# A change to a kernel

A Trainium2 kernel in raw Bass. Each change is traced through the code before it is run; then its result is given, and at the end why.

## The inputs

From the reference program:

~~~python
kernel_name = 'mk_gnn_preln_d2_gnn_r64_57b8d2'
~~~

The reference program's inputs, by name, type and shape:

~~~text
x: float32 [100000, 64]
src: int32 [25000]
dst: int32 [25000]
edge_attr_32: float32 [25000, 32]
L0_gnn_W_conv: float32 [64, 64]
L0_gnn_b_conv: float32 [64]
L0_gnn_W_res: float32 [64, 64]
L0_gnn_b_res: float32 [64]
L0_gnn_gamma: float32 [64]
L0_gnn_beta: float32 [64]
L1_gnn_W_m1: float32 [160, 80]
L1_gnn_b_m1: float32 [80]
L1_gnn_W_m2: float32 [80, 64]
L1_gnn_b_m2: float32 [64]
L1_gnn_W_c1: float32 [128, 96]
L1_gnn_b_c1: float32 [96]
L1_gnn_W_c2: float32 [96, 64]
L1_gnn_b_c2: float32 [64]
~~~

## The kernel

This version passes the check below. Parts that the changes do not touch are left out, as marked.

~~~python
from contextlib import ExitStack
import concourse.bass as bass
from concourse import mybir
F32 = mybir.dt.float32
BF16 = mybir.dt.bfloat16
I32 = mybir.dt.int32
ALU = mybir.AluOpType
ACT = mybir.ActivationFunctionType
AX = mybir.AxisListType.X
P = 128
D = 64
DE = 32
EJ = 4
EW = EJ * D
ER = 2 * EJ
EC = ER * D
EG = P * EJ
R = 16
RD = R * D
K = RD // P
STEP = P * R
HALF = 512
# ... lines 23 to 33 left out
XB = 8
STASH = 9
class Stage:
    def __init__(self, sem, incs=1):
        self.sem, self.incs = sem, incs
    def after(self, step, k=None):
        return step * self.incs + (self.incs if k is None else k)
    def part(self, eng, step, k):
        if step >= 0:
            eng.wait_ge(self.sem, step * self.incs + k)
    def done(self, eng, step):
        self.part(eng, step, self.incs)
class Slots:
    def __init__(self, sems, incs=16):
        self.sems, self.incs = sems, incs
    def of(self, step):
        return self.sems[step % len(self.sems)]
    def after(self, step):
        return (step // len(self.sems) + 1) * self.incs
    def done(self, eng, step):
        if step >= 0:
            eng.wait_ge(self.of(step), self.after(step))
# ... lines 56 to 58 left out
def program(nc, t, out):
# ... lines 60 to 62 left out
    NS = N // STEP
# ... lines 64 to 67 left out
    S = NS + 1
    G = NG + 1
    PAIRS = NS // 2 + 1
    H1, H2 = 80, 96
    with ExitStack() as ctx:
        def sb(name, shape, dt=F32):
            return ctx.enter_context(nc.sbuf_tensor(name, shape, dt))
        def pb(name):
            return ctx.enter_context(nc.psum_tensor(name, [P, 2 * HALF], F32))
        def sem(name):
            return ctx.enter_context(nc.semaphore(name))
        def stage(name, incs=1):
            return Stage(sem(name), incs)
# ... lines 81 to 83 left out
        r_rows = nc.dram_tensor("r_rows", (S, P, RD), F32).ap()
        edge_x = nc.dram_tensor("edge_x", (G, P, EC), F32).ap()
        edge_r = nc.dram_tensor("edge_r", (G, P, EC), F32).ap()
        edge_agg = nc.dram_tensor("edge_agg", (G, P, EW), F32).ap()
        prev_row = nc.dram_tensor("prev_row", (E,), F32).ap()
        next_row = nc.dram_tensor("next_row", (E,), F32).ap()
        ident = sb("ident", [P, P])
        fold = sb("fold", [P, D])
# ... lines 92 to 101 stand in the diff
        for name, n in PACKED:
            at[name] = packed[:, c0:c0 + n]
            c0 += n
        wres2, wc1_node, wc1, wm2 = at["wres2"], at["wc1_node"], at["wc1"], at["wm2"][0:H1, :]
        wconv = at["wconv"][0:D + 1, :]
        wc2 = at["wc2"][0:H2, :]
# ... lines 108 to 114 stand in the diff
        src_idx, dst_idx = edge_idx[:, 0, :], edge_idx[:, 1, :]
        put_first = sb("put_first", [P, G * EJ], I32)
# ... lines 117 to 124 left out
        cT = [sb(f"cT{b}", [H2, 2, HALF]) for b in range(2)]
# ... lines 126 to 134 left out
        rsum = sb("rsum", [P, 2 * S])
        rsq = sb("rsq", [P, S])
        stat = sb("stat", [P, 6, 2 * R + 2 * ER])
        flat = gout[1]
        prev_idx = zero[:, 0:G * EJ].bitcast(I32)
# ... lines 140 to 148 stand in the diff
        esq = [esq_wide[:, q * EC:(q + 1) * EC] for q in range(2)]
        rr = [sb(f"rr{q}", [P, EC]) for q in range(6)]
        prod = sb("prod", [P, EW])
# ... lines 152 to 154 left out
        heT = [sb(f"heT{q}", [P, EG]) for q in range(2)]
        inv = [sb(f"inv{q}", [P, EJ]) for q in range(2)]
        ragg = [sb(f"ragg{q}", [P, EW]) for q in range(2)]
# ... lines 158 to 160 left out
        ga = [weighted[q][:, :, :].rearrange("p j d -> p (j d)")[:, 0:EW] for q in range(2)]
# ... lines 162 to 165 left out
        x2e = [t_[:, :] for t_ in rr[4:6]] + [hT[:, q * EG:(q + 1) * EG] for q in range(2)]
        h2e = [t_[:, q * EG:(q + 1) * EG] for t_ in xt[1:4] for q in range(2)]
        dst_x2 = [t_[:, q * EG:(q + 1) * EG] for t_ in xt[4:6] for q in range(2)]
# ... lines 169 to 177 left out
        bnw = heT[0][:, :].rearrange("p (i d) -> p i d", d=D)
        W = [pb(f"banks{i}") for i in range(4)]
        def bank(i):
            return W[i // 2][:, (i % 2) * HALF:(i % 2 + 1) * HALF]
        bank_sum = bank(3)
        s_w = sem("weights_loaded")
        s_idx = sem("edge_idx_loaded")
        s_near = sem("dst_neighbours_loaded")
        s_same = sem("same_rows_stored")
# ... lines 187 to 193 stand in the diff
        s_bnp = sem("bn_summed")
        A_x = slots("x_loaded", XS)
# ... lines 196 to 204 left out
        A_relu = stage("r_ready", 2)
# ... lines 206 to 223 left out
        E_tc = stage("edge_hT_copied")
        E_r = stage("edge_r_product")
# ... lines 226 to 231 stand in the diff
        G_p = slots("agg_scattered", 4, 16 * EJ)
        G_a = slots("edge_agg_gathered", RS, 16 * EJ)
# ... lines 234 to 251 left out
        B_fin = stage("final_row_ready", 2)
        B_st = slots("final_rows_stored", 4)
# ... lines 254 to 266 stand in the diff
        C_h = stage("edge_h2_ready")
        C_t = stage("edge_h2_transposed")
# ... lines 269 to 289 left out
        def edges_of(g):
            return P if g < NG else PT
        def pair_shape(k):
            return (P, EG) if 2 * k + 1 < G else (D, edges_of(2 * k) * EJ)
        def group_of(n):
            return G - 1 - n
# ... lines 296 to 299 left out
        def is_group(g):
            return 0 <= g < G
        def blocks(a, p):
            return a if p == P else a.rearrange("f (k n) -> f k n", n=P)[:, :, 0:p]
        def rows(a):
            return a.rearrange("p (r d) -> p r d", d=D)
        def side(a, k):
            return a.rearrange("p (j s d) -> p j s d", s=2, d=D)[:, :, k, :]
        def per_row(a, n=D):
            return a.unsqueeze(2).broadcast_to([a.shape[0], a.shape[1], n])
        def cols(a, w):
# ... lines 311 to 316 stand in the diff
        @block.sync
        def _(sp):
            def load_x(s):
                A_ctr.done(sp, s - XS)
                p = nodes_of(s)
                sp.dma_start(xt[s % XS][0:p, :], dense_rows(x, s)).then_inc(A_x.of(s), 16)
# ... lines 323 to 325 left out
            sp.dma_start(packed[:, :], t["weights"]).then_inc(s_w, 16)
# ... lines 327 to 334 left out
            def store_r(s):
                sp.wait_ge(A_relu.sem, A_relu.after(s))
# ... lines 337 to 340 left out
                sp.dma_start(o, i).then_inc(A_st.of(s), 16)
# ... lines 342 to 346 left out
            def stash_x(n0, n1):
                for n in range(n0, n1):
                    g = group_of(n)
                    p = edges_of(g)
                    sp.wait_ge(G_x.of(n), G_x.after(n))
                    sp.dma_start(edge_x[g][0:p, :], x_ring[n % RS][0:p, :]).then_inc(X_st.of(n), 16)
# ... lines 353 to 366 left out
            def load_edge_x(n):
                E_ctr.done(sp, n - 4)
                sp.wait_ge(X_st.of(n), X_st.after(n))
                g = group_of(n)
                p = edges_of(g)
                sp.dma_start(xe[n % 4][0:p, :], edge_x[g][0:p, :]).then_inc(E_x.of(n), 16)
            def load_same(to, a, g, k, p0, p1, loaded):
                c = edges_of(g) * EJ
                sp.dma_start(to[p0:p1, 0:c], a[g * EG:g * EG + c].unsqueeze(0).broadcast_to([p1 - p0, c]))\
                  .then_inc(loaded.of(k), 16)
            def load_next(n):
                E_scan.done(sp, n - 2)
                load_same(same[n % 2], next_row, group_of(n), n, 0, D + 1, E_sm)
# ... lines 380 to 387 stand in the diff
            sp.wait_ge(s_same, 32)
            for n in range(4):
                load_edge_x(n)
            store_r(S - 1)
# ... lines 392 to 406 left out
            def load_rows(s):
                if s < XS:
                    sp.wait_ge(A_ctr.sem, A_ctr.after(S - 1))
# ... lines 410 to 414 left out
                sp.dma_start(blocks(x2T[s % XB][:, :], p), blocks(xT[s], p)).then_inc(B_x.of(s), 16)
            def load_r(s):
                if s == 0:
                    sp.wait_ge(A_rsq.sem, A_rsq.after(S - 1))
                    A_st.all_done(sp, S)
                    sp.wait_ge(s_zero, 16 * S)
                B_x2.done(sp, s - 4)
                p = nodes_of(s)
                sp.dma_start(blocks(rn[s % 4][:, :], p), blocks(r_rows[s], p)).then_inc(B_r.of(s), 16)
            def store_final(s):
                B_fin.done(sp, s)
                p = nodes_of(s)
# ... lines 427 to 439 stand in the diff
                c = edges_of(g) * EJ
                q = (g % 4) * DE
                sp.dma_start(attr[q:q + DE, 0:c], eaT[:, g * EG:g * EG + c]).then_inc(C_ea.of(g), 16)
            def load_prev(n):
# ... lines 444 to 446 left out
                elif n < MS:
                    sp.wait_ge(B_x2.sem, B_x2.after(S - 3))
                load_same(mask[n % MS], prev_row, min(n, G - 1), n, 0, D, C_sm)
                load_same(mask[n % MS], prev_row, max(n - LAG, 0), n, D, P, C_sm)
            def stash_agg(g0, g1):
                for g in range(g0, g1):
                    p = edges_of(g)
                    sp.wait_ge(G_a.of(g), G_a.after(g))
                    sp.dma_start(edge_agg[g][0:p, :], agg_ring[g % RS][0:p, :]).then_inc(Y_st.of(g), 16)
# ... lines 456 to 499 left out
            B_st.all_done(sp, S)
            C_put.all_done(sp, G)
        @block.gpsimd
        def _(pool):
            A = nc.gpsimd
# ... lines 505 to 511 stand in the diff
            limit = pool.to_reg(N - 1)
# ... lines 513 to 515 left out
            def gather(to, table, idx, signal):
                A.indirect_dma_start(to, None, table[:, :], bass.IndirectOffsetOnAxis(ap=idx, axis=0),
                                     bounds_check=limit, oob_is_err=False).then_inc(signal, 16)
            def scatter(table, idx, rows_of, signal):
                A.indirect_dma_start(table[:, :], bass.IndirectOffsetOnAxis(ap=idx, axis=0), rows_of, None,
# ... lines 521 to 556 left out
            pool.wait_ge(s_zero, 16 * S)
# ... lines 558 to 566 left out
        def _(dve):
            V = nc.vector
            def inverse_sqrt(total, tmp, n_mean, eps, done, midway=None):
# ... lines 570 to 577 left out
                done(V.scalar_tensor_tensor(out=a, in0=y, scalar=64.0 / 9, in1=y, op0=ALU.mult, op1=ALU.mult))
                done(V.tensor_tensor(a, a, v, ALU.mult))
                done(V.scalar_tensor_tensor(out=a, in0=a, scalar=-10.0 / 3, in1=a, op0=ALU.add, op1=ALU.mult))
                done(V.scalar_tensor_tensor(out=y, in0=a, scalar=5.0, in1=y, op0=ALU.add, op1=ALU.mult))
            def in_stage(st, step):
                k = [0]
                def done(ins):
                    k[0] += 1
# ... lines 586 to 592 stand in the diff
                V.memset(less_mean[h * D:(h + 1) * D, (1 - h) * D:(2 - h) * D], 0.0)
            for q, value in enumerate((LN_EPS, 4.0 * LN_EPS)):
# ... lines 595 to 615 stand in the diff
                for k in range(2):
                    V.tensor_tensor(flat[0:FP, (3 + k) * FC:(4 + k) * FC], flat[0:FP, k * FC:(k + 1) * FC].bitcast(I32),
# ... lines 618 to 622 left out
                V.tensor_scalar(first[:, :], same_prev, -1.0, 1.0, ALU.mult, ALU.add).then_inc(s_v, 1)
                V.scalar_tensor_tensor(out=put_first[:, :], in0=same_prev, scalar=float(BEYOND), in1=dst_idx,
                                       op0=ALU.mult, op1=ALU.add).then_inc(s_put, 1)
                V.scalar_tensor_tensor(out=put_last[:, :], in0=same_next, scalar=float(BEYOND), in1=dst_idx,
                                       op0=ALU.mult, op1=ALU.add).then_inc(s_put, 1)
# ... lines 628 to 630 left out
            def sum_squares(total, squares, squared, step, st):
                squared.done(dve, step)
                V.tensor_reduce(total, rows(squares), AX, ALU.add).then_inc(st.sem, 1)
# ... lines 634 to 637 left out
            def polish(k, p, c0, c1):
# ... lines 639 to 645 left out
                V.tensor_tensor(a, a, v, ALU.mult).then_inc(A_inv.sem, 1)
# ... lines 647 to 696 left out
            def edge_score(n):
# ... lines 698 to 702 left out
                V.tensor_tensor(rows(prod[0:p, :]), side(t_, 0), side(t_, 1), ALU.mult).then_inc(E_sc.sem, 1)
                dve.wait_ge(E_sc.sem, E_sc.after(n, 1))
                E_exp.done(dve, n - 2)
                V.tensor_reduce(score[n % 2][0:p, :], rows(prod[0:p, :]), AX, ALU.add).then_inc(E_sc.sem, 1)
# ... lines 707 to 712 left out
            def edge_scan(n):
                c = edges_of(group_of(n)) * EJ
                dve.wait_ge(E_wt.sem, E_wt.after(n))
                dve.wait_ge(E_sm.of(n), E_sm.after(n))
# ... lines 717 to 719 left out
                V.tensor_tensor_scan(sums[n % 2][:, 0:c][:, ::-1], same[n % 2][0:D + 1, 0:c][:, ::-1],
                                     bank(4 + n % 2)[0:D + 1, 0:c][:, ::-1], carry,
                                     ALU.mult, ALU.add).then_inc(E_scan.sem, 1)
            def edge_finish(n):
# ... lines 724 to 728 left out
                here = rows(agg_of(g, p))
                V.reciprocal(i_, acc[:, :, D]).then_inc(E_f.sem, 1)
                dve.wait_ge(E_f.sem, E_f.after(n, 1))
                V.tensor_tensor(i_, i_, first[0:p, g * EJ:(g + 1) * EJ], ALU.mult).then_inc(E_f.sem, 1)
                dve.wait_ge(E_f.sem, E_f.after(n, 2))
                V.tensor_tensor(here, acc[:, :, 0:D], per_row(i_), ALU.mult).then_inc(E_f.sem, 1)
            def edge_agg_r(n):
# ... lines 736 to 745 stand in the diff
                    if is_group(n):
                        edge_center(n)
                    if is_group(n - 2):
                        edge_weight(n - 2)
                for n in (a, b):
                    if is_group(n - 4):
                        edge_finish(n - 4)
                    if is_group(n):
                        p = edges_of(group_of(n))
# ... lines 755 to 766 left out
            def link(ins):
                c[0] += 1
                ins.then_inc(s_bnd, 1)
                dve.wait_ge(s_bnd, c[0])
            dve.wait_ge(A_relu.sem, A_relu.after(S - 1))
            dve.wait_ge(A_rsq.sem, A_rsq.after(S - 1))
# ... lines 773 to 796 left out
            def add_r(s):
                p = nodes_of(s)
                here = blocks(x2T[s % XB][:, :], p)
# ... lines 800 to 817 left out
            def add_out(u):
                s, p, c = half_of(u)
                here = blocks(x2T[s % XB][:, c], p)
                dve.wait_ge(B_og.sem, u + 1)
                V.tensor_tensor(here, here, blocks(gout[s % 2][:, c], p), ALU.add).then_inc(B_g.sem, 1)
            def final_half(u):
                s, p, c = half_of(u)
                here = h2[s % 4][0:p, c]
                dve.wait_ge(B_bt.sem, u + 1)
                V.tensor_tensor(here, bank(6)[0:p, :], here, ALU.add).then_inc(B_fin.sem, 1)
# ... lines 828 to 840 left out
            for i in range(PAIRS + 1):
# ... lines 842 to 852 left out
                    sum_x2(b + 2)
                invert_pair(i + 1, lambda: each((final_half, u - 1)))
# ... lines 855 to 863 stand in the diff
                r_ = slice(0 if low else D, P if high else D)
                c_ = EG if low and high else edges_of(n if low else g) * EJ
                if low:
                    dve.wait_ge(C_ft.sem, C_ft.after(n))
                    C_x.done(dve, n - 2)
# ... lines 869 to 871 left out
                dve.wait_ge(C_sm.of(n), C_sm.after(n))
                C_sc.done(dve, n - 1)
                V.tensor_tensor_scan(scanned[n % 2][r_, 0:c_], mask[n % MS][r_, 0:c_], bank(0)[r_, 0:c_],
                                     carry[1 - n % 2][r_, :], ALU.mult, ALU.add).then_inc(C_sc.sem, 1)
                dve.wait_ge(C_sc.sem, C_sc.after(n, 1))
                V.tensor_copy(carry[n % 2][r_, :], scanned[n % 2][r_, c_ - 1:c_]).then_inc(C_sc.sem, 1)
            def sum_x2(g):
                p = edges_of(g)
                c_ = p * EJ
                here = x2e[g % 4][:, 0:c_]
                dve.wait_ge(C_r.sem, C_r.after(g))
                dve.wait_ge(C_xt.sem, C_xt.after(g))
                V.tensor_tensor(here, here, bank(1)[:, 0:c_], ALU.add).then_inc(C_x.sem, 1)
                dve.wait_ge(C_x.sem, C_x.after(g, 1))
                dve.wait_ge(C_sc.sem, C_sc.after(g, 1))
                here = x2e[g % 4][0:D, 0:c_]
                V.scalar_tensor_tensor(out=here, in0=scanned[g % 2][0:D, 0:c_], scalar=bn2[0:D, 0:1], in1=here,
                                       op0=ALU.mult, op1=ALU.add).then_inc(C_x.sem, 1)
# ... lines 890 to 893 left out
            def pair_sum(k):
                w, c_ = pair_shape(k)
                here = outT[k % 2][0:w, 0:c_]
                dve.wait_ge(C_og.sem, C_og.after(k))
                V.tensor_tensor(here, here, dst_x2[k % 4][0:w, 0:c_], ALU.add).then_inc(C_g.sem, 1)
# ... lines 899 to 906 left out
            for i in range(-3, PAIRS + 2):
# ... lines 908 to 918 left out
                if is_group(a + 2):
# ... lines 920 to 933 stand in the diff
        @block.scalar
        def _(act):
            A = nc.scalar
            act.wait_ge(s_w, 16)
            def square(s, ready, summed, st):
# ... lines 939 to 941 left out
                A.activation(sq[s % 2][0:p, :], xc4[s % 4][0:p, :], ACT.Square).then_inc(st.sem, 1)
            def seed_roots(k, p, c0, c1, last_step):
                total, v, root = (stat[0:p, q, c0:c1] for q in (1, 2, 3))
                A_ss.done(act, last_step)
                A.activation(root, total, ACT.Sqrt, bias=root_bias[0:p, 1:2], scale=4.0 / D).then_inc(A_seed.sem, 1)
                A.activation(v, total, ACT.Identity, bias=root_bias[0:p, 0:1], scale=1.0 / D).then_inc(A_seed.sem, 1)
            def copy_hT(s):
                p = nodes_of(s)
                for b in range(2):
# ... lines 951 to 953 left out
                    A.activation(blocks(hT2[s % 2][:, c], p), blocks(W[0][:, c], p), ACT.Copy).then_inc(A_ht.sem, 1)
            def relu_r(s):
# ... lines 956 to 958 left out
                for b in range(2):
                    c = slice(b * HALF, (b + 1) * HALF)
                    act.wait_ge(A_r.sem, A_r.after(s, b + 1))
                    A.activation(blocks(rT[s % 2][:, c], p), blocks(W[1][:, c], p), ACT.Relu, bias=bres2[:, :],
                                 accum_out=rsum[:, 2 * s + b:2 * s + b + 1]).then_inc(A_relu.sem, 1)
            def square_r(s):
                p = nodes_of(s)
                act.wait_ge(A_relu.sem, A_relu.after(s))
# ... lines 967 to 989 left out
            def edge_square(n, p, ready, summed, st):
                ready.done(act, n)
                summed.done(act, n - 2)
                A.activation(esq[n % 2][0:p, :], ec[n % 4][0:p, :], ACT.Square).then_inc(st.sem, 1)
            def edge_exp(n):
# ... lines 995 to 997 left out
                A.activation(weighted[n % 2][0:p, :, D], score[n % 2][0:p, :], ACT.Exp, bias=shift[0:p, :])\
                 .then_inc(E_exp.sem, 1)
            def copy_heT(n):
                p = edges_of(group_of(n))
                act.wait_ge(E_t.sem, E_t.after(n))
                E_r.done(act, n - 2)
                A.activation(blocks(heT[n % 2][:, :], p), blocks(bank(6), p), ACT.Copy).then_inc(E_tc.sem, 1)
            def relu_edges(n):
# ... lines 1006 to 1013 stand in the diff
                act.wait_ge(E_f.sem, E_f.after(n))
                E_stat.done(act, n - 2)
                A.activation(aggsq[n % 2][0:p, :], agg_of(g, p), ACT.Square).then_inc(E_asq.sem, 1)
            def square_group(n):
                if is_group(n):
                    edge_square(n, edges_of(group_of(n)), E_ctr, E_ss, E_sq)
# ... lines 1020 to 1037 left out
            def norm_r(s):
                p = nodes_of(s)
                here = blocks(rn[s % 4][:, :], p)
                act.wait_ge(B_r.of(s), B_r.after(s))
                A.activation(here, here, ACT.Identity, bias=bn2[:, 1:2], scale=bn2[:, 0:1]).then_inc(B_rb.sem, 1)
# ... lines 1043 to 1053 left out
            def gelu_c(u):
# ... lines 1055 to 1057 left out
                to = cT[u % 2]
# ... lines 1059 to 1075 left out
            for u in range(2 * S + 2):
# ... lines 1077 to 1090 left out
                    norm_r(s + 5)
                if u % 4 == 3 and is_step(s + 6):
# ... lines 1093 to 1105 stand in the diff
                C_cen.done(act, g)
                C_ss.done(act, g - 2)
                if g == 0:
                    B_st.done(act, S - 4)
                A.activation(esq[g % 2][0:p, :], bank(3 + g % 2)[0:p, :], ACT.Square).then_inc(C_sq.sem, 1)
            def keep_dst(g):
                p = edges_of(g)
                h = (g % 2) * D
                act.wait_ge(C_x.sem, C_x.after(g))
# ... lines 1115 to 1121 stand in the diff
                C_m1.done(act, g - 4)
                if g == 0:
                    act.wait_ge(B_ss.sem, B_ss.after(S - 1))
                A.activation(pairT[g % 4][:, 0:c], bank(5)[:, 0:c], ACT.Copy).then_inc(C_tc.sem, 1)
            def edge_gelu1(g):
# ... lines 1127 to 1129 left out
                A.activation(m1T[g % 2][0:H1, 0:c], bank(2)[0:H1, 0:c], ACT.Gelu, bias=bm1[:, :]).then_inc(C_g1.sem, 1)
            def edge_gelu2(g):
                c = edges_of(g) * EJ
                act.wait_ge(C_m2.sem, C_m2.after(g))
                here = bank(0)[D:P, 0:c]
                A.activation(here, here, ACT.Gelu, bias=bm2[D:P, :]).then_inc(C_g2.sem, 1)
            def place_dst(g):
                c = edges_of(g) * EJ
                act.wait_ge(C_sc.sem, C_sc.after(g + LAG))
                if is_group(g + LAG):
                    act.wait_ge(C_x.sem, C_x.after(g + LAG))
                A.activation(scanned[g % 2][0:D, 0:c], pairT[g % 4][0:D, 0:c], ACT.Copy).then_inc(C_z.sem, 1)
            def edge_gelu_c(g):
# ... lines 1143 to 1145 left out
                if g == 0:
                    act.wait_ge(B_x2.sem, B_x2.after(S - 1))
# ... lines 1148 to 1155 left out
            for i in range(-2, PAIRS + 2):
# ... lines 1157 to 1163 left out
                for do, g in ((copy_edge, b), (edge_gelu2, q), (place_dst, p), (keep_dst, a + 2), (square_edges, a + 2),
                              (edge_gelu_c, p), (norm_edges, b + 4), (place_dst, q), (square_edges, b + 2),
                              (keep_dst, b + 2), (edge_gelu1, a), (edge_gelu_c, q)):
                    if is_group(g):
                        do(g)
        @block.tensor
        def _(pe):
# ... lines 1171 to 1178 stand in the diff
                    c = (4 * b + i) * P
                    ins = T.transpose(to[:, c:c + p], xc4[s % 4][0:p, c:c + P], ident[0:p, 0:p])
                ins.then_inc(st.sem, 1)
            def r_product(s, b):
# ... lines 1183 to 1185 left out
                A_relu.part(pe, s - 1, b + 1)
                T.matmul(blocks(W[1][:, c], p), wres2[:, :], blocks(hT2[s % 2][:, c], p), start=True, stop=True)\
                 .then_inc(A_r.sem, 1)
            for i in range(PAIRS):
                pair = [s for s in (2 * i, 2 * i + 1) if is_step(s)]
                for s in pair:
                    pe.wait_ge(A_h.sem, A_h.after(s))
                    for b in range(2):
                        A_ht.part(pe, s - 1, b + 1)
                        transpose_h(s, b, W[0], A_t)
# ... lines 1196 to 1202 stand in the diff
                E_scan.done(pe, n - 2)
                for j in range(EJ):
                    ins = T.transpose(bank(4 + n % 2)[0:D + 1, j * p:(j + 1) * p], weighted[n % 2][0:p, j, :],
                                      ident[0:p, 0:p])
                ins.then_inc(E_wt.sem, 1)
            def conv_product(n):
                p = edges_of(group_of(n))
                pe.wait_ge(E_scan.sem, E_scan.after(n))
                E_f.part(pe, n - 2, 3)
                if n < 2:
                    pe.wait_ge(A_ht.sem, A_ht.after(S - 1))
                for j in range(EJ):
                    ins = T.matmul(bank(n % 2)[0:p, j * (D + 1):(j + 1) * (D + 1)], sums[n % 2][:, j * p:(j + 1) * p],
                                   wconv[:, :], start=(j == 0), stop=(j == EJ - 1))
                ins.then_inc(E_acc.sem, 1)
            def transpose_edges(n):
                p = edges_of(group_of(n))
                pe.wait_ge(E_h.sem, E_h.after(n))
                E_tc.done(pe, n - 1)
                for j in range(EJ):
                    ins = T.transpose(bank(6)[:, j * P:j * P + p], ec[n % 4][0:p, j * P:(j + 1) * P], ident[0:p, 0:p])
                ins.then_inc(E_t.sem, 1)
            def edge_r_product(n):
# ... lines 1226 to 1235 stand in the diff
                pe.wait_ge(E_f.sem, E_f.after(n))
                pe.wait_ge(E_ra.sem, E_ra.after(n))
                if n == 0:
                    pe.wait_ge(A_relu.sem, A_relu.after(S - 1))
                T.matmul(bank_sum[:, 0:EW], ones[0:p, :], agg_of(g, p), start=(n == 0), stop=False)
                T.matmul(bank_sum[:, EW:2 * EW], twos[0:p, :], ragg[n % 2][0:p, :], start=False, stop=False)
                pe.wait_ge(E_asq.sem, E_asq.after(n))
                T.matmul(bank_sum[:, EW:2 * EW], ones[0:p, :], aggsq[n % 2][0:p, :], start=False, stop=(n == G - 1))\
# ... lines 1244 to 1249 stand in the diff
                if is_group(a):
                    transpose_edges(a)
# ... lines 1252 to 1265 left out
            T.matmul(bank(4)[:, 0:P], ones[:, :], bnz[:, :, :].rearrange("p a d -> p (a d)"),
                     start=True, stop=True).then_inc(s_bnp, 1)
            def center_x2(u):
                s, b = u // 2, u % 2
                p = nodes_of(s)
# ... lines 1271 to 1277 stand in the diff
                    ins = T.matmul(W[s % 2][0:p, c:c + P], x2T[s % XB][:, c:c + p], less_mean[:, :],
                                   start=(i == 0), stop=(i == 3))
                ins.then_inc(B_cen.sem, 1)
            def transpose_h2(u):
# ... lines 1282 to 1284 left out
                B_fin.part(pe, (u - 4) // 2, u % 2 + 1)
                if u == 0:
                    pe.wait_ge(s_bnd, BN_DONE)
                for i in range(4):
                    c = (4 * b + i) * P
                    ins = T.transpose(bank(6)[:, i * P:i * P + p], h2[s % 4][0:p, c:c + P], ident[0:p, 0:p])
                ins.then_inc(B_t.sem, 1)
            def c_product(u):
# ... lines 1293 to 1297 left out
                for i in range(2):
                    ins = T.matmul(blocks(bank(4 + i)[0:H2, :], p), wc1_node[i * D:i * D + D, :],
                                   blocks(hT[i * D:i * D + D, c], p), start=True, stop=True)
                ins.then_inc(B_c.sem, 1)
            def out_product(u):
# ... lines 1303 to 1306 left out
                for i in range(2):
                    ins = T.matmul(blocks(bank(7)[i * D:i * D + D, :], p), wc2[:, :], blocks(cT[u % 2][:, i, :], p),
                                   start=True, stop=True)
                ins.then_inc(B_o.sem, 1)
            def transpose_back(u):
# ... lines 1312 to 1318 left out
                for i in range(4):
                    c = (4 * b + i) * P
                    ins = T.transpose(bank(6)[0:p, i * P:(i + 1) * P], x2T[s % XB][:, c:c + p], ident[:, :])
                ins.then_inc(B_bt.sem, 1)
# ... lines 1323 to 1336 left out
                    c_product(u)
            def edge_blocks(to, source, p):
# ... lines 1339 to 1355 stand in the diff
                C_sc.part(pe, n - 1, 1)
                for j in range(EJ):
                    ins = T.transpose(bank(0)[0:D, j * p:(j + 1) * p], agg_of(n, p)[:, j * D:(j + 1) * D], ident[0:p, 0:p])
                ins.then_inc(C_ft.sem, 1)
            def center_edges(g):
                p = edges_of(g)
                to = bank(3 + g % 2)
                pe.wait_ge(C_x.sem, C_x.after(g))
                C_h.done(pe, g - 2)
                if g == 1:
                    pe.wait_ge(B_cg.sem, B_cg.after(S - 1))
                for j in range(EJ):
                    ins = T.matmul(to[0:p, j * P:(j + 1) * P], x2e[g % 4][:, j * p:(j + 1) * p], less_mean[:, :],
                                   start=(j == 0), stop=(j == EJ - 1))
                ins.then_inc(C_cen.sem, 1)
            def transpose_pair(g):
# ... lines 1372 to 1374 left out
                for j in range(EJ):
                    ins = T.transpose(bank(5)[:, j * p:(j + 1) * p], h2e[g % 6][0:p, j * P:(j + 1) * P], ident[0:p, 0:p])
                ins.then_inc(C_t.sem, 1)
            def message1(g):
                c = edges_of(g) * EJ
                k = (g % 4) * DE
                pe.wait_ge(C_ea.of(g), C_ea.after(g))
# ... lines 1382 to 1386 left out
            def message2(g):
# ... lines 1388 to 1392 left out
            def edge_c(g):
# ... lines 1394 to 1396 left out
                if g == 0:
                    pe.wait_ge(B_fin.sem, B_fin.after(S - 1))
                T.matmul(bank(6)[0:H2, 0:c], wc1[:, :], scanned[g % 2][:, 0:c], start=True, stop=True)\
                 .then_inc(C_c.sem, 1)
            def pair_out(k):
                C_fin.done(pe, 2 * k - 1)
                if k == 0:
                    pe.wait_ge(B_og.sem, B_og.after(S - 1))
                for g in range(2 * k, min(2 * k + 2, G)):
# ... lines 1406 to 1408 left out
                    ins = T.matmul(bank(7)[h:h + D, 0:c], wc2[:, :], ecT[g % 2][0:H2, 0:c], start=True, stop=True)
                ins.then_inc(C_o.sem, 1)
            def pair_back(k):
# ... lines 1412 to 1414 left out
                for j in range(EJ):
                    ins = T.transpose(bank(7)[0:p, j * P:j * P + w], outT[k % 2][0:w, j * p:(j + 1) * p], ident[0:w, 0:w])
                ins.then_inc(C_bt.sem, 1)
# ... lines 1418 to 1425 stand in the diff
                    pair_out(i - 2)
                for do, g in ((transpose_pair, b), (message2, q), (transpose_agg, b + 2), (transpose_x, b + 2),
                              (center_edges, a + 2)):
                    if is_group(g):
# ... lines 1430 to 1436 stand in the diff
FC = 200
# ... lines 1438 to 1445 stand in the diff
    for h in (slice(0, D), slice(D, P)):
        out["wres2"][h, h] = a["L0_gnn_W_res"]
        out["wc1_node"][h, :] = a["L1_gnn_W_c1"][0:D]
        out["bres2"][h, 0] = a["L0_gnn_b_res"]
        out["bc2"][h, 0] = a["L1_gnn_b_c2"]
# ... lines 1451 to 1458 left out
    for q in range(0, P, DE):
        out["wm1_edge"][q:q + DE, :] = a["L1_gnn_W_m1"][2 * D:2 * D + DE]
    out["bm1"][0:80, 0] = a["L1_gnn_b_m1"]
    out["bm2"][D:P, 0] = a["L1_gnn_b_m2"]
# ... lines 1463 to 1471 stand in the diff
    steps = -(-len(x) // STEP)
    pad = np.zeros((steps * STEP, D), np.float32)
    pad[:len(x)] = x
    pad = pad.reshape(steps, P, K, 2, D).transpose(0, 3, 4, 2, 1)
    return pad.reshape(steps, P, RD)
def edge_layout(src, dst):
    import numpy as np
    E = len(src)
    G = -(-E // EG)
# ... lines 1481 to 1512 left out
~~~

## The check

Each version is built for the chip and then run in the instruction-level simulator with its race detector on. The run must end, and the outputs must be finite and agree with the reference within bounds. A version can fail by a data race, a semaphore race, a deadlock, NaN or inf, wrong values, a read of memory that it has not written, or a refusal by the build. The simulator fills memory that was never written with NaN and refuses most reads of bytes that still belong to an earlier tile.

## Change 1, to the kernel above

~~~diff
--- before.py
+++ after.py
@@ -92,10 +92,8 @@
         less_mean = sb("less_mean", [P, P])
         ones = sb("ones", [P, P])
         twos = sb("twos", [P, P])
-        ones16 = sb("ones16", [D + 1, P], BF16)
         shift = sb("shift", [P, 1])
         root_bias = sb("root_bias", [P, 2])
-        bias16 = sb("bias16", [D + 1, 2, K, D], BF16)
         packed = sb("packed", [P, t["weights"].shape[1]])
         at = {}
         c0 = 0
@@ -108,7 +106,6 @@
         wm1, wm1_edge = at["wm1"], at["wm1_edge"]
         bres2, bm1, bm2, bc1, bc2 = at["bres2"], at["bm1"][0:H1, :], at["bm2"], at["bc1"][0:H2, :], at["bc2"]
         bn_in = at["bn_in"].rearrange("p (k d) -> p k d", k=2)
-        bias_in = at["bias_in"][0:D + 1, :].rearrange("p (k d) -> p k d", k=2)
         bn = sb("bn", [P, 2, D])
         bn2 = sb("bn2", [P, 2])
         edge_idx = sb("edge_idx", [P, 2, G * EJ], I32)
@@ -140,9 +137,6 @@
         next_idx = zero[:, G * EJ:2 * G * EJ].bitcast(I32)
         same_prev = zero[:, 2 * G * EJ:3 * G * EJ]
         same_next = zero[:, 3 * G * EJ:4 * G * EJ]
-        spare = cT[0][:, :, :].rearrange("p a n -> p (a n)")
-        bias_rest = spare[0:D + 1, 0:4 * D].rearrange("p (i b d) -> p i b d", i=2, b=2)
-        bias_part = spare[0:D + 1, 4 * D:7 * D].bitcast(BF16).rearrange("p (i b d) -> p i b d", i=3, b=2)
         agg = sb("agg", [P, G * EW])
         xe = [sb(f"xe{q}", [P, EC]) for q in range(4)]
         ec = [ec_wide[q // 2][:, (q % 2) * EC:(q % 2 + 1) * EC] for q in range(4)]
@@ -187,7 +181,6 @@
         s_c = sem("pool_constants")
         s_m = sem("vector_constants")
         s_v = sem("vector_setup")
-        s_b = sem("vector_bias_parts")
         s_put = sem("put_indices_ready")
         s_zero = sem("agg_rows_zeroed")
         s_bnd = sem("bn_vector")
@@ -226,6 +219,7 @@
         E_relu = stage("edge_r_ready")
         E_st = slots("edge_r_stored", 6)
         E_f = stage("agg_ready", 3)
+        E_rd = stage("dst_r_transposed")
         E_ra = stage("agg_times_r")
         E_asq = stage("agg_squared")
         E_stat = stage("edge_stats_added")
@@ -254,13 +248,13 @@
         C_ld = slots("edge_rows_loaded", 4, 48)
         C_ea = slots("edge_attr_loaded", 4)
         C_sm = slots("same_prev_loaded", MS, 32)
-        C_ga = stage("edge_agg_added")
-        C_rt = stage("edge_r_transposed")
+        C_ga = stage("edge_agg_added", 2)
         C_r = stage("edge_r_normed")
         C_xt = stage("edge_x_transposed")
         C_ft = stage("agg_transposed")
         C_sc = stage("filled_and_summed", 2)
         C_x = stage("edge_x2_summed", 2)
+        C_keep = stage("dst_x2_kept")
         C_cen = stage("edge_x2_centered")
         C_sq = stage("edge_x2_squared")
         C_ss = stage("edge_x2_squares_summed")
@@ -311,6 +305,10 @@
             return a.unsqueeze(1).broadcast_to([a.shape[0], w, a.shape[1]])
         def agg_of(g, p):
             return agg[0:p, g * EW:(g + 1) * EW]
+        def r_dst(n, p):
+            return bank(2)[0:p, (n % 2) * EW:(n % 2 + 1) * EW]
+        def packed_blocks(a, p):
+            return a if p == P else a[:, 0:p * EJ].rearrange("f (k n) -> f k n", n=p)
         def idx_of(a, g, j, p):
             return a[0:p, g * EJ + j:g * EJ + j + 1]
         block = ctx.enter_context(nc.Block())
@@ -380,8 +378,8 @@
             def store_edge_r(n):
                 sp.wait_ge(E_relu.sem, E_relu.after(n))
                 g = group_of(n)
-                p = edges_of(g)
-                sp.dma_start(edge_r[g][0:p, :], rr[n % 6][0:p, :]).then_inc(E_st.of(n), 16)
+                c = edges_of(g) * EJ
+                sp.dma_start(edge_r[g][:, 0:c], rr[n % 6][:, 0:c]).then_inc(E_st.of(n), 16)
             def zero_rows(s):
                 p = nodes_of(s)
                 sp.dma_start(dense_rows(agg_rows, s), zero[0:p, :]).then_inc(s_zero, 16)
@@ -427,13 +425,14 @@
                 sp.dma_start(dense_rows(out, s), h2[s % 4][0:p, :]).then_inc(B_st.of(s), 16)
             def load_edges(g):
                 C_xt.done(sp, g - 4)
+                C_r.done(sp, g - 4)
                 sp.wait_ge(Y_st.of(g), Y_st.after(g))
                 if g < 4:
                     E_st.all_done(sp, G)
                     sp.wait_ge(E_stat.sem, E_stat.after(G - 1))
                 p = edges_of(g)
                 sp.dma_start(xe[g % 4][0:p, :], edge_x[g][0:p, :]).then_inc(C_ld.of(g), 16)
-                sp.dma_start(rr[g % 4][0:p, :], edge_r[g][0:p, :]).then_inc(C_ld.of(g), 16)
+                sp.dma_start(rr[g % 4][:, 0:p * EJ], edge_r[g][:, 0:p * EJ]).then_inc(C_ld.of(g), 16)
                 sp.dma_start(ga[g % 4][0:p, :], edge_agg[g][0:p, :]).then_inc(C_ld.of(g), 16)
             def load_attr(g):
                 C_m1.done(sp, g - 4)
@@ -505,7 +504,6 @@
             A.memset(ident[:, :], 0.0).then_inc(s_c, 1)
             A.memset(ones[:, :], 1.0)
             A.memset(twos[:, :], 2.0)
-            A.memset(ones16[:, :], 1.0)
             pool.wait_ge(s_c, 1)
             A.affine_select(out=ident[:, :], in_=ident[:, :], compare_op=ALU.not_equal, fill=1.0,
                             base=0, pattern=[[-1, P]], channel_multiplier=1).then_inc(s_c, 1)
@@ -586,7 +584,6 @@
                     ins.then_inc(st.sem, 1)
                     st.part(dve, step, k[0])
                 return done
-            V.memset(bias16[:, :, :, :], 0.0)
             V.memset(stat[:, :, :], 1.0)
             for h in range(2):
                 V.memset(less_mean[h * D:(h + 1) * D, h * D:(h + 1) * D], -1.0 / D)
@@ -595,21 +592,8 @@
                 V.memset(root_bias[:, q:q + 1], value)
             V.memset(shift[:, :], -SHIFT).then_inc(s_m, 1)
             def setup_weights():
-                dve.wait_ge(s_w, 16)
-                V.tensor_copy(bias_part[:, 0, :, :], bias_in[:, :, :]).then_inc(s_b, 1)
-                dve.wait_ge(s_b, 1)
-                for i in range(2):
-                    V.tensor_tensor(bias_rest[:, i, :, :], bias_in[:, :, :] if i == 0 else bias_rest[:, 0, :, :],
-                                    bias_part[:, i, :, :], ALU.subtract).then_inc(s_b, 1)
-                    dve.wait_ge(s_b, 2 + 2 * i)
-                    V.tensor_copy(bias_part[:, i + 1, :, :], bias_rest[:, i, :, :]).then_inc(s_b, 1)
-                    dve.wait_ge(s_b, 3 + 2 * i)
-                for i in range(3):
-                    for b in range(2):
-                        V.tensor_copy(bias16[32 * i:32 * i + 1, b, :, :],
-                                      cols(bias_part[32 * i:32 * i + 1, i, b, :], K)).then_inc(s_b, 1)
                 dve.wait_ge(s_c, 2)
-                V.tensor_tensor(fold[:, :], ident[:, 0:D], ident[:, D:P], ALU.add).then_inc(s_b, 1)
+                V.tensor_tensor(fold[:, :], ident[:, 0:D], ident[:, D:P], ALU.add).then_inc(s_m, 1)
                 V.tensor_tensor(less_mean[:, :], less_mean[:, :], ident[:, :], ALU.add).then_inc(s_m, 1)
             def setup_same():
                 dve.wait_ge(s_near, 32)
@@ -736,10 +720,9 @@
                 g = group_of(n)
                 p = edges_of(g)
                 dve.wait_ge(E_f.sem, E_f.after(n))
-                dve.wait_ge(E_relu.sem, E_relu.after(n))
+                dve.wait_ge(E_rd.sem, E_rd.after(min(n | 1, G - 1)))
                 E_stat.done(dve, n - 2)
-                V.tensor_tensor(rows(ragg[n % 2][0:p, :]), rows(agg_of(g, p)), side(rr[n % 6][0:p, :], 0), ALU.mult)\
-                 .then_inc(E_ra.sem, 1)
+                V.tensor_tensor(ragg[n % 2][0:p, :], agg_of(g, p), r_dst(n, p), ALU.mult).then_inc(E_ra.sem, 1)
             for i in range(PAIRS + 2):
                 a, b = 2 * i, 2 * i + 1
                 for n in (a, b):
@@ -855,9 +838,12 @@
                 each((add_out, u), (relu_half, u + 4), (final_half, u), (relu_half, u + 5))
             def add_agg(g):
                 p = edges_of(g)
-                here = side(rr[g % 4][0:p, :], 1)
+                here = side(xe[g % 4][0:p, :], 1)
+                more = rows(ga[g % 4][0:p, :])
                 dve.wait_ge(C_ld.of(g), C_ld.after(g))
-                V.tensor_tensor(here, here, rows(ga[g % 4][0:p, :]), ALU.add).then_inc(C_ga.sem, 1)
+                V.tensor_tensor(more, more, cols(bn[0:p, 0, :], EJ), ALU.mult).then_inc(C_ga.sem, 1)
+                C_ga.part(dve, g, 1)
+                V.tensor_tensor(here, here, more, ALU.add).then_inc(C_ga.sem, 1)
             def scan(n):
                 g = n - LAG
                 low, high = is_group(n), is_group(g)
@@ -920,14 +906,14 @@
                     sum_x2(a + 2)
                 if is_group(a - 4):
                     pair_sum(i - 2)
-                if is_group(b + 4):
-                    add_agg(b + 4)
+                if is_group(a + 4):
+                    add_agg(a + 4)
                 if 0 <= b + 2 < G + LAG:
                     scan(b + 2)
                 if is_group(b + 2):
                     sum_x2(b + 2)
-                if is_group(a + 6):
-                    add_agg(a + 6)
+                if is_group(b + 4):
+                    add_agg(b + 4)
                 for g in (a - 4, b - 4):
                     if is_group(g):
                         edge_final(g)
@@ -1006,8 +992,9 @@
                 p = edges_of(group_of(n))
                 act.wait_ge(E_r.sem, E_r.after(n))
                 E_st.done(act, n - 6)
-                E_ra.done(act, n - 6)
-                A.activation(rr[n % 6][0:p, :], bank(7)[0:p, :], ACT.Relu).then_inc(E_relu.sem, 1)
+                E_rd.done(act, n - 6)
+                A.activation(packed_blocks(rr[n % 6][:, :], p), blocks(bank(7), p), ACT.Relu, bias=bres2[:, :])\
+                 .then_inc(E_relu.sem, 1)
             def square_agg(n):
                 g = group_of(n)
                 p = edges_of(g)
@@ -1093,13 +1080,14 @@
                     norm_r(s + 6)
             def norm_edges(g):
                 p = edges_of(g)
-                act.wait_ge(C_rt.sem, C_rt.after(g))
+                act.wait_ge(C_ld.of(g), C_ld.after(g))
                 C_cen.done(act, g - 4)
+                C_keep.done(act, g - 4)
                 if g == 0:
                     act.wait_ge(E_stat.sem, E_stat.after(G - 1))
                     act.wait_ge(B_c.sem, B_c.after(S - 1))
                 c = p * EJ
-                A.activation(x2e[g % 4][:, 0:c], bank(1)[:, 0:c], ACT.Identity, bias=bn2[:, 1:2],
+                A.activation(x2e[g % 4][:, 0:c], rr[g % 4][:, 0:c], ACT.Identity, bias=bn2[:, 1:2],
                              scale=bn2[:, 0:1]).then_inc(C_r.sem, 1)
             def square_edges(g):
                 p = edges_of(g)
@@ -1115,7 +1103,8 @@
                 C_g.done(act, g // 2 - 4)
                 if g == 0:
                     act.wait_ge(B_bt.sem, B_bt.after(S - 1))
-                A.activation(dst_x2[(g // 2) % 4][h:h + D, 0:p * EJ], x2e[g % 4][0:D, 0:p * EJ], ACT.Copy)
+                A.activation(dst_x2[(g // 2) % 4][h:h + D, 0:p * EJ], x2e[g % 4][0:D, 0:p * EJ], ACT.Copy)\
+                 .then_inc(C_keep.sem, 1)
             def copy_edge(g):
                 c = edges_of(g) * EJ
                 act.wait_ge(C_t.sem, C_t.after(g))
@@ -1171,8 +1160,6 @@
             T = nc.tensor
             pe.wait_ge(s_c, 2)
             pe.wait_ge(s_w, 16)
-            b_res = bias16[:, 0, :, :].rearrange("p r d -> p (r d)")
-            b_out = bias16[:, 1, :, :].rearrange("p r d -> p (r d)")
             def transpose_h(s, b, to, st):
                 p = nodes_of(s)
                 for i in range(4):
@@ -1196,7 +1183,6 @@
                 for s in pair:
                     for b in range(2):
                         r_product(s, b)
-            pe.wait_ge(s_b, 12)
             def transpose_weighted(n):
                 p = edges_of(group_of(n))
                 pe.wait_ge(E_w.sem, E_w.after(n))
@@ -1226,10 +1212,18 @@
                 p = edges_of(group_of(n))
                 pe.wait_ge(E_tc.sem, E_tc.after(n))
                 E_relu.done(pe, n - 1)
+                T.matmul(blocks(bank(7), p), wres2[:, :], blocks(heT[n % 2][:, :], p), start=True, stop=True)\
+                 .then_inc(E_r.sem, 1)
+            def transpose_r_dst(n):
+                p = edges_of(group_of(n))
+                pe.wait_ge(E_relu.sem, E_relu.after(n))
+                E_ra.done(pe, n - n % 2 - 1)
+                if n == 0:
+                    pe.wait_ge(A_relu.sem, A_relu.after(S - 1))
+                to = r_dst(n, p)
                 for j in range(EJ):
-                    T.matmul(bank(7)[0:p, j * P:(j + 1) * P], heT[n % 2][:, j * P:j * P + p], wres2[:, :],
-                             start=(j == 0), stop=False)
-                T.matmul(bank(7)[0:p, :], ones16[:, 0:p], b_res, start=False, stop=True).then_inc(E_r.sem, 1)
+                    ins = T.transpose(to[:, j * D:(j + 1) * D], rr[n % 6][0:D, j * p:(j + 1) * p], ident[0:D, 0:D])
+                ins.then_inc(E_rd.sem, 1)
             def edge_stats(n):
                 g = group_of(n)
                 p = edges_of(g)
@@ -1244,6 +1238,9 @@
                  .then_inc(E_stat.sem, 1)
             for i in range(PAIRS + 2):
                 a, b = 2 * i, 2 * i + 1
+                for n in (a - 4, b - 4):
+                    if is_group(n):
+                        transpose_r_dst(n)
                 for n in (a - 2, b - 2):
                     if is_group(n):
                         transpose_weighted(n)
@@ -1271,7 +1268,7 @@
                 pe.wait_ge(B_x2.sem, B_x2.after(s))
                 B_h.part(pe, s - 2, b + 1)
                 if u == 0:
-                    pe.wait_ge(s_m, 2)
+                    pe.wait_ge(s_m, 3)
                     pe.wait_ge(E_f.sem, E_f.after(G - 1))
                 for i in range(4):
                     c = (4 * b + i) * P
@@ -1339,17 +1336,11 @@
                 for j in range(EJ):
                     ins = T.transpose(to[:, j * p:(j + 1) * p], source[0:p, j * P:(j + 1) * P], ident[0:p, 0:p])
                 return ins
-            def transpose_r(g):
+            def transpose_x(g):
                 pe.wait_ge(C_ga.sem, C_ga.after(g))
-                C_x.part(pe, g - 2 if g % 2 else g - 3, 1)
-                C_r.done(pe, g - 1)
+                C_x.part(pe, g - 1, 1)
                 if g == 0:
                     pe.wait_ge(B_h.sem, B_h.after(S - 1))
-                edge_blocks(bank(1), rr[g % 4], edges_of(g)).then_inc(C_rt.sem, 1)
-            def transpose_x(g):
-                pe.wait_ge(C_ld.of(g), C_ld.after(g))
-                C_r.done(pe, min(g + 2 - g % 2, G - 1))
-                C_x.part(pe, g - 1, 1)
                 edge_blocks(bank(1), xe[g % 4], edges_of(g)).then_inc(C_xt.sem, 1)
             def transpose_agg(n):
                 p = edges_of(n)
@@ -1418,8 +1409,8 @@
             for i in range(-2, PAIRS + 2):
                 a, b = 2 * i, 2 * i + 1
                 p, q = a - 2, b - 2
-                for do, g in ((transpose_r, a + 4), (message1, q), (message2, p), (transpose_agg, a + 2),
-                              (transpose_x, a + 2), (transpose_pair, a)):
+                for do, g in ((message1, q), (message2, p), (transpose_agg, a + 2), (transpose_x, a + 2),
+                              (transpose_pair, a)):
                     if is_group(g):
                         do(g)
                 if is_group(a - 4):
@@ -1430,7 +1421,7 @@
                         do(g)
                 if is_group(a - 4):
                     pair_back(i - 2)
-                for do, g in ((edge_c, p), (transpose_r, b + 4), (center_edges, b + 2), (message1, a), (edge_c, q)):
+                for do, g in ((edge_c, p), (center_edges, b + 2), (message1, a), (edge_c, q)):
                     if is_group(g):
                         do(g)
 FP = 125
@@ -1438,8 +1429,7 @@
 BN_PARTS = 4
 BN_DONE = 24
 PACKED = (("wres2", 128), ("wc1_node", 96), ("wc1", 96), ("wm2", 128), ("wconv", 65), ("wc2", 64), ("wm1", 80),
-          ("wm1_edge", 80), ("bres2", 1), ("bm1", 1), ("bm2", 1), ("bc1", 1), ("bc2", 1), ("bn_in", 128),
-          ("bias_in", 128))
+          ("wm1_edge", 80), ("bres2", 1), ("bm1", 1), ("bm2", 1), ("bc1", 1), ("bc2", 1), ("bn_in", 128))
 def packed_weights(a):
     import numpy as np
     out = {name: np.zeros((P, n), np.float32) for name, n in PACKED}
@@ -1463,9 +1453,6 @@
     out["bc1"][0:96, 0] = a["L1_gnn_b_c1"]
     out["bn_in"][:, 0:D] = a["L0_gnn_gamma"]
     out["bn_in"][:, D:2 * D] = a["L0_gnn_beta"]
-    for p in (0, 32, 64):
-        out["bias_in"][p, 0:D] = a["L0_gnn_b_res"]
-        out["bias_in"][p, D:2 * D] = a["L1_gnn_b_c2"]
     return np.concatenate([out[name] for name, _ in PACKED], axis=1)
 def node_layout(x):
     import numpy as np
~~~

### Trace

1. Hunks in order.
- SBUF: `ones16`, `bias16`, `bias_in`, `spare`, `bias_rest` and `bias_part` go.
- Semaphores: `s_b` and `C_rt` go; `E_rd` and `C_keep` come; `C_ga` becomes two per step. The count is unchanged.
- Helpers: `r_dst` (half of bank 2), `packed_blocks`.
- SP: `edge_r` is stored and loaded as `[:, 0:c]` on 128 partitions; `load_edges` gains `C_r.done(sp, g - 4)`.
- Pool and DVE setup: the `ones16` memset and the bias chain go; `fold` now increments `s_m`.
- DVE: `edge_agg_r` reads bank 2; `add_agg` scales `ga` and adds it into `xe`, at a+4 and b+4.
- ACT: `relu_edges` gains a bias and packed output; `norm_edges` reads `rr`; `keep_dst` increments `C_keep`.
- PE: edge product is one matmul; `transpose_r_dst` is new; `transpose_r` goes; `transpose_x` takes over its `C_ga` and g == 0 `B_h` guards; `s_m` wait becomes 3.
- Packing: `bias_in` goes from the table.

2. Edge product. `heT` column j*128+e holds dst features in partitions 0-63 and src features in 64-127. The old form gave heT.T @ wres2, edges on partitions. The new one, `T.matmul(blocks(bank(7), p), wres2[:, :], blocks(heT[n % 2][:, :], p)...)`, gives wres2.T @ heT: features on partitions, at most 512 fp32 columns, one bank. wres2 has W_res on both diagonal blocks. `bres2` holds b_res in both halves, so the per-partition Relu bias replaces the ones row. For p<128 the matmul output and ACT input have shape [128,4,p], and `packed_blocks` gives [128,4,p] with stride p. Shapes agree.

3. Does `rr` mean the same to its readers? `transpose_r_dst` takes `rr[n % 6][0:D, j*p:(j+1)*p]`, the dst half, and puts [p,64] at column j*64 of the half bank. Identity is [64,64], matching the 64 input partitions. `agg_of` also runs j*64+d. DVE multiplies one SBUF and one PSUM operand, which is legal. `norm_edges` reads `rr[:, 0:c]` at j*p+e, the order that `edge_blocks` produced earlier. Store, DRAM and load all use width p*EJ, so no unwritten column is read.

4. Bank 2 collision? The Trainium skill's PSUM page says PE writing and DVE reading one bank and quadrant together is an error, even at disjoint columns; both halves lie in bank 2. PE at n=0,1 waits `E_ra.done(pe, -1)`, nothing; at n=2 and n=3 it waits step 1, value 2. DVE at n=0 and 1 waits `E_rd.after(1)` = 2; at n=2,3 it waits 4. Thus both transposes of a pair end before either read, and both reads end before the next pair's writes. For odd G the last n waits `min(n | 1, G - 1)` = G-1. Phase A's reads of bank 2 are closed by `A_relu.after(S - 1)` at n=0. Later PE writers follow `edge_stats`, which waited `E_ra` for every n.

5. Can this pair wait hang? PE trip i begins with `transpose_r_dst(a-4)` and `(b-4)`, needing E_relu(b-4) and E_ra(a-5). E_ra(a-5) belongs to the preceding pair, which DVE finishes at `edge_finish(n - 4)` one trip earlier. The call position of `edge_r_product` is omitted; `transpose_edges(a)` comes two trips before. Last trip i=PAIRS+1 gives b-4 = 2*PAIRS-1, the last group the pair loops can cover. No printed cycle appears.

6. Reuse of `rr`. ACT overwrites slot n%6 after `E_st.done(n-6)` and `E_rd.done(n-6)`, so SP and PE have both finished. In the edge phase DVE reads `rr` no longer. The first C loads wait all E_st and E_stat(G-1); E_stat(G-1) follows E_ra(G-1), which follows E_rd(G-1). `x2e[0:2]` are rr[4:6]; ACT's `C_ld` wait carries the E_st guard to them.

7. Phase C slots. Load g=4 overwrites xe[0], rr[0], ga[0]. The xe reader closes with C_xt(0), the rr reader with the new C_r(0), and ga's DVE accesses with C_ga(0), which C_xt(0) follows. `norm_edges(4)` overwrites x2e[0] after C_cen(0) and C_keep(0); C_keep rises once per group in order.

8. Values in `add_agg`. Earlier x2 = x + scale*(r+agg) + shift; now scale*r + shift sits in x2e and scale*agg joins x on the src side. The dst side still uses `scalar=bn2[0:D, 0:1]`. `bn[0:p, 0, :]` must hold the scale on every partition. `bn_in` fills all partitions and the ones matmul sums onto all; `fold` is the natural way to bn2. The lines computing bn are omitted. Multiply to add is closed by `C_ga.part(dve, g, 1)`, value 2g+1, and PE waits 2g+2.

9. Bank 1 now has only `transpose_x` writing and DVE reading. Group g waits `C_x.part(pe, g - 1, 1)`, the first add of g-1. At g=0 the B_h(S-1) guard has moved along. The second waits that `transpose_r` carried concerned ACT reads that no longer exist.

10. Order of phase C. DVE trip i runs add_agg(a+4), needing load(a+4), hence C_xt(a) from PE trip i-1 and C_r(a) from ACT trip i-2. At i=-2 this covers 0 and 1. PE's transpose_x(a+2) then needs C_ga from DVE trip i-1. This is later than the old a+6 on DVE but still one trip ahead. ACT's norm_edges(b+4) waits only the load, weaker than the removed chain through PE.

11. Removed waits. DVE's `s_w` wait: ACT and PE wait it, and DVE waits A_relu before the BN work. PE's `s_b >= 12` also covered `fold`; its readers are on DVE, after DVE's own waits in the edge phase on later DVE increments. Counts on `s_m`: shift 1, fold 2, less_mean 3, and `pe.wait_ge(s_m, 3)` fits.

12. Does the less_mean add still follow its memsets? Formerly the chain's `dve.wait_ge(s_b, 1)` stood between them; now only `dve.wait_ge(s_c, 2)`, a Pool signal, does inside the function. The VectorE page says the drain does not make same-engine read-after-write safe. However, `setup_weights` is a function whose call is omitted; any self-wait, or a wait on ACT's A_seed, before the call orders it. The printed lines do not settle it, so it remains a residual risk of a data race.

13. Weighing: layout, bank 2 pairing, slot reuse and counts all close. The riskiest new access, DVE's read of bank 2, is closed by `E_rd.after(min(n | 1, G - 1))` with `E_ra.done(pe, n - n % 2 - 1)`. Remaining doubts are the less_mean ordering and the content of bn, both on unprinted lines. The version is expected to pass.

Verdict before the run: it passes the check (chance of passing: 72 in 100).

### Result

The version passed the check.

## Why change 1 passed

A near version failed with a data race:

~~~text
RaceCondition: Single-core race (core 0)
WRITE(rr4) without proper synchronization with prior op READ(rr4) which is Activation instruction #1083, but this WRITE is only synchronized with Activation instructions through #1081.
Prior Instruction I-11902 : ACT Activation wait:S[x2_plus_out_transposed]>=98 out=[dt.float32@xt4_set:[[1024, 64], [1, 512]]] in=[dt.float32@rr4_set:[[512, 64], [1, 512]], 0, 1, 0] func=ActivationFunctionType.Copy 
[cut]
~~~

From that version to this one:

~~~diff
--- before.py
+++ after.py
@@ -255,4 +255,5 @@
         C_sc = stage("filled_and_summed", 2)
         C_x = stage("edge_x2_summed", 2)
+        C_keep = stage("dst_x2_kept")
         C_cen = stage("edge_x2_centered")
         C_sq = stage("edge_x2_squared")
@@ -1082,4 +1083,5 @@
                 act.wait_ge(C_ld.of(g), C_ld.after(g))
                 C_cen.done(act, g - 4)
+                C_keep.done(act, g - 4)
                 if g == 0:
                     act.wait_ge(E_stat.sem, E_stat.after(G - 1))
@@ -1102,5 +1104,6 @@
                 if g == 0:
                     act.wait_ge(B_bt.sem, B_bt.after(S - 1))
-                A.activation(dst_x2[(g // 2) % 4][h:h + D, 0:p * EJ], x2e[g % 4][0:D, 0:p * EJ], ACT.Copy)
+                A.activation(dst_x2[(g // 2) % 4][h:h + D, 0:p * EJ], x2e[g % 4][0:D, 0:p * EJ], ACT.Copy)\
+                 .then_inc(C_keep.sem, 1)
             def copy_edge(g):
                 c = edges_of(g) * EJ
~~~

The likeliest break was the reuse of `x2e[0]`, which is `rr[4]`. `keep_dst(0)` reads it on ACT, and `norm_edges(4)` overwrites it, also on ACT.

In the passing kernel before, `norm_edges(g)` waited `C_rt`, and `transpose_r(g)` on PE had first waited `C_r.done(pe, g - 1)`. For g=4 that is the completion of `norm_edges(3)`. At i=-1 ACT issues `keep_dst(a + 2)` = 0 ahead of `norm_edges(b + 4)` = 3, so the semaphore trail covered the read.

The change deletes `transpose_r` and this trail. What replaces it is `.then_inc(C_keep.sem, 1)` on the copy and `C_keep.done(act, g - 4)`, value 1 at g=4.

The near version lacks just those lines and the `C_keep` stage itself. Its message names a READ(rr4) by an ACT Copy of 64 partitions into `xt4`, the shape of `keep_dst` at an even g. The attached wait on `x2_plus_out_transposed` likely is the g == 0 wait on `B_bt`. The write was synchronized with ACT only through #1081, and the read is #1083. The writer is not named; likely it is `norm_edges(4)`.

With `norm_edges(4)` as the writer, the message shows the deciding rule: the checker wants a semaphore path even between two ACT instructions with no drain between them. What a chip would do without `C_keep`: not run.

The trace in hindsight. The forecast was right. Step 7 decided it: it pairs the overwrite of x2e[0] with `C_cen(0)` and `C_keep(0)`.

False: step 10, "waits only the load"; `norm_edges` also waits `C_cen.done(act, g - 4)` and `C_keep.done(act, g - 4)`. False: step 9, "concerned ACT reads that no longer exist"; `C_r.done(pe, g - 1)` also ordered ACT's `keep_dst` read of `x2e`, which remains. So step 13's choice of the bank 2 read as riskiest missed where the near version broke. Also wrong: step 5 lets `E_ra(a-5)` come with `edge_finish(n - 4)`; that function raises `E_f`, and `E_ra` is raised by `edge_agg_r`, whose call is left out.

Steps 5, 8, 10 and 12 rest partly on left-out lines. The pass settles, for the simulator, step 12's doubt about the less_mean order, step 8's about the content of bn, and the hang doubts of steps 5 and 10.

To carry over. When a change removes a cross-engine stage, list every access its waits ordered indirectly, reads by the waiting engine itself included, and find the wait or explicit drain that now covers each one before its buffer is reused.
